# A change to a kernel

A Trainium2 kernel in raw Bass. Each change is traced through the code before it is run; then its result is given, and at the end why.

## The inputs

From the reference program:

~~~python
kernel_name = 'mk_gnn_preln_d2_gnn_r8_7b115a'
~~~

The reference program's inputs, by name, type and shape:

~~~text
x: float32 [12500, 128]
src: int32 [212500]
dst: int32 [212500]
edge_type_8: int32 [212500]
L0_gnn_W_rel: float32 [8, 128, 128]
L0_gnn_W_self: float32 [128, 128]
L0_gnn_b_conv: float32 [128]
L0_gnn_ln1_g: float32 [128]
L0_gnn_ln1_b: float32 [128]
L0_gnn_ln2_g: float32 [128]
L0_gnn_ln2_b: float32 [128]
L0_gnn_W1: float32 [128, 512]
L0_gnn_b1: float32 [512]
L0_gnn_W2: float32 [512, 128]
L0_gnn_b2: float32 [128]
L1_gnn_coeffs_t: float32 [3]
L1_gnn_lin_weight: float32 [3, 128, 128]
L1_gnn_lin_bias: float32 [3, 128]
L1_gnn_att_src: float32 [3, 1, 4, 32]
L1_gnn_att_dst: float32 [3, 1, 4, 32]
~~~

## The kernel

This version passes the check below. Parts that the changes do not touch are left out, as marked.

~~~python
import concourse.bass as bass
import numpy as np
from concourse import mybir
from contextlib import ExitStack
P = 128
N, E, D, R, H = 12500, 212500, 128, 8, 512
HEADS, HC = 4, 32
BLOCKS = -(-N // P)
TAIL_ROWS = N - (BLOCKS - 1) * P
CHUNKS = 16
GROUP = CHUNKS * P
GROUPS = -(-E // GROUP)
# ... lines 13 to 15 left out
WIDE = 14
# ... lines 17 to 21 left out
XT = D + HEADS
HD = HC + 1
RUNS = 4
MAIN = GROUPS - 1
SLOTS = 4
QUAD = 4
SHIFT = 2
QUADS = -(-(BLOCKS + SHIFT) // QUAD)
# ... lines 30 to 36 stand in the diff
LAST = E - (GROUPS - 1) * GROUP
EARLY = 8
EARLY_STEP = 2 * SLOTS
EARLY_FIRST = EARLY_STEP + SLOTS * LAG - 1
EARLY_GROUPS = range(EARLY_FIRST, EARLY_FIRST + EARLY * EARLY_STEP, EARLY_STEP)
PIECES = CHUNKS // QUAD
STAGES = 5
EVEN = (GROUPS - 1) // 16 * 16
assert AHEAD - 1 == (MAIN - 3) // SLOTS - LAG and (BLOCKS + SHIFT) % QUAD == 0 and BLOCKS % WIDE == 0 and FIRST_TURN + -(-2 * CHUNKS // TURNS) <= WIDE and BLOCKS % BATCH == 0 and GROUPS % SLOTS == 0 and BLOCKS % 2 == 0 and (MAIN - 3) % SLOTS == 0
# ... lines 46 to 52 left out
class Chain:
    def __init__(self, eng, sem, base=0):
        self.eng, self.sem, self.base, self.n = eng, sem, base, 0
    def step(self, ins):
        self.beside(ins)
        self.wait()
    def beside(self, ins):
        self.n += 1
        ins.then_inc(self.sem, 1)
    def wait(self):
        self.eng.wait_ge(self.sem, self.base + self.n)
class Attention:
    def __init__(self, sem, kind):
# ... lines 66 to 71 left out
        self.node_ps = sem(f"{kind}_node_ps")
        self.fade_asked = sem(f"{kind}_fade_asked")
        self.fade_ready = sem(f"{kind}_fade_ready")
        self.z_ready = sem(f"{kind}_z_ready")
# ... lines 76 to 81 stand in the diff
    def __init__(self, sem):
        self.sem = sem
    def __call__(self, eng):
        eng.sem_inc(self.sem, 1)
RSQRT_STEPS = 4 + 3 * NEWTON
# ... lines 87 to 96 left out
STATS_STEPS = 2 + RSQRT_STEPS + 1
def stats_steps(nc, chain, stop, rows, stats, mv, var, tmp, rstd, shift):
    v = nc.vector
    n = len(rows)
    stop(chain.eng)
    for j, row in enumerate(rows[:-1]):
        v.bn_stats(stats[:, j, :], row)
    chain.step(v.bn_stats(stats[:, n - 1, :], rows[-1]))
    stop(chain.eng)
    for j in range(n - 1):
        v.bn_aggr(mv[:, j, :], stats[:, j, :])
    chain.step(v.bn_aggr(mv[:, n - 1, :], stats[:, n - 1, :]))
    rsqrt_steps(nc, chain, rstd, mv[:, :, 1], tmp, var)
    chain.step(v.scalar_tensor_tensor(shift, mv[:, :, 0], -1.0, rstd, ALU.mult, ALU.mult))
def build(nc, x, src, dst, typ, W_rel, W_self, b_conv, g1, b1n, g2, b2n, W1, b1, W2, b2,
# ... lines 112 to 116 left out
    early_rows = dram("early_rows", (EARLY, P, CHUNKS, D))
    ctx = ExitStack()
    with ctx:
        sb = lambda name, shape, dt=f32: ctx.enter_context(nc.sbuf_tensor(name, shape, dt))
        pb = lambda name, shape, dt=f32: ctx.enter_context(nc.psum_tensor(name, shape, dt))
        sem = lambda name: ctx.enter_context(nc.semaphore(name))
# ... lines 123 to 156 left out
        early_idx = sb("early_idx", [P, EARLY, CHUNKS], u32)
        early_typ = sb("early_typ", [P, EARLY, CHUNKS])
        early_raw = sb("early_raw", [P, 2, QUAD, D])
# ... lines 160 to 172 left out
        A, Y, X = (sb(name, [P, QUAD, D]) for name in ("A", "Y", "X"))
# ... lines 174 to 178 left out
        G = sb("G", [P, SLOTS, CHUNKS, XT])
        onehot = sb("onehot", [P, CHUNKS, P])
        M = sb("M", [P, CHUNKS, HEADS, HD])
# ... lines 182 to 184 left out
        Z = sb("Z", [P, 5, HEADS])
# ... lines 186 to 199 left out
        g_flat = G[:, :, :, :].rearrange("p s a b -> p (s a b)")
        o_flat = onehot[:, :, :].rearrange("p a b -> p (a b)")
        m_flat = M[:, :, :, :].rearrange("p c h k -> p (c h k)")
# ... lines 203 to 246 left out
        early_flat = G[:, SLOTS - 1, :, :].rearrange("p c k -> p (c k)")
        early_sum, w_rel = early_flat[:, 0:R * D], early_flat[:, R * D:2 * R * D]
        stage = [early_raw[:, k, :, :] for k in range(2)] + [A[:, :, :], Y[:, :, :], X[:, :, :]]
# ... lines 250 to 261 left out
        h_norm, h_ready, hT_ps, hT_sb, xw_ps, xwB_ps, xwA_sb, xwB_sb = (sem(n) for n in (
            "h_norm", "h_ready", "hT_ps", "hT_sb", "xw_ps", "xwB_ps", "xwA_sb", "xwB_sb"))
        s_store = [sem(f"s_store{k}") for k in range(STORES)]
        tables_ready = [sem("tables_ready0"), sem("tables_ready1")]
# ... lines 266 to 273 stand in the diff
        c_dense = sem("c_dense")
        agg_set, self_rows, self_t, self_sb, self_ps, self_done = (sem(n) for n in (
            "agg_set", "self_rows", "self_t", "self_sb", "self_ps", "self_done"))
        s_xt, s_mid, s_back, mid_ready, dense_over = (sem(n) for n in ("s_xt", "s_mid", "s_back", "mid_ready", "dense_over"))
# ... lines 278 to 283 left out
        groups, listed = Attention(sem, "group"), Attention(sem, "listed")
        rest_free, rest_idx, rest_gathered = sem("rest_free"), sem("rest_idx"), sem("rest_gathered")
        fin_done, s_out, c_fin = sem("fin_done"), sem("s_out"), sem("c_fin")
        def early_of(n):
            return n // 2 if n // 2 < EARLY else None
# ... lines 289 to 293 left out
        dve_stop, pe_stop, sp_stop, pool_stop, act_stop = (Stops(sem(f"{n}_stop")) for n in ("dve", "pe", "sp", "pool", "act"))
# ... lines 295 to 298 left out
        def load_rest(eng, i):
            ways = eng.value_load(rest[0:1, 2, bass.ds(i, 1)], min_val=1, max_val=BLOCKS * RUNS)
            passes = eng.value_load(rest[0:1, 3, bass.ds(i, 1)], min_val=0, max_val=GROUPS * BLOCKS * RUNS)
            return ways, passes
# ... lines 303 to 317 left out
        def _(sp):
# ... lines 319 to 323 left out
            lo, hi = EARLY_STEP * GROUP, (EARLY + 1) * EARLY_STEP * GROUP
            for tile, arr in ((early_idx[:, :, :].bitcast(i32), src), (early_typ[:, :, :].bitcast(i32), typ)):
                sp.dma_start(tile, arr[lo:hi].rearrange("(m k p c) -> k p m c", k=EARLY_STEP, p=P, c=CHUNKS)[EARLY_STEP - 1, :, :, :]).then_inc(early_set, 16)
# ... lines 327 to 356 left out
            def load_rows(m, piece):
                k = m * PIECES + piece
                if k > 1:
                    sp.wait_ge(hot_used, (k - 1) * 2 * QUAD)
                sp.dma_start(early_raw[:, k % 2, :, :], early_rows[m, :, piece * QUAD:(piece + 1) * QUAD, :]).then_inc(rows_ready[k % 2], 16)
            def load_weights(m):
                sp.wait_ge(agg_done, EARLY_GROUPS[m] - SLOTS + 1)
# ... lines 364 to 371 stand in the diff
                store_xt(n, first_of(n))
                if n % 2 == 0:
# ... lines 374 to 379 stand in the diff
                else:
                    store_quad(n, first_of(n))
                if n == 0:
# ... lines 383 to 413 left out
        def _(pool):
# ... lines 415 to 453 left out
            def gather(table, s, width, done):
                for c in range(CHUNKS):
                    g.indirect_dma_start(out=G[:, s, c, 0:width], out_offset=None, in_=table,
                                         in_offset=bass.IndirectOffsetOnAxis(ap=idx[:, s, c:c + 1], axis=0)).then_inc(done, 16)
            pool.wait_ge(early_set, 32)
# ... lines 459 to 469 left out
            for i in range(EARLY * 4):
# ... lines 471 to 473 left out
            keep_rows(EARLY * 4 - 1)
# ... lines 475 to 484 left out
            for gr in range(SLOTS, MAIN):
                first_gather(gr, gr % SLOTS)
            pool.wait_ge(idx_ready[0], MAIN + 1)
            pool.wait_ge(agg_done, MAIN - SLOTS + 1)
            pool_stop(pool)
            gather(rel_table, MAIN % SLOTS, D, again_gathered)
            pool.wait_ge(s_plan, 2)
            n = load_count(pool)
            with pool.Fori(0, n) as i:
# ... lines 494 to 496 left out
                gather(rel_table, MAIN % SLOTS, D, again_gathered)
# ... lines 498 to 501 left out
            with pool.Fori(0, n) as i:
                pool.wait_ge(rest_idx, i + 1)
                pool.wait_ge(rest_free, i + 1)
                pool_stop(pool)
                gather(xt_table, MAIN % SLOTS, XT, rest_gathered)
            def att_gather(gr, s, first=False):
# ... lines 508 to 513 stand in the diff
                gather(xt_table, s, XT, gathered[1][s])
            for s in range(SLOTS):
                att_gather(s, s, True)
            with pool.Fori(0, (MAIN - SLOTS) // SLOTS) as i:
                for s in range(SLOTS):
                    att_gather(i * SLOTS + s + SLOTS, s)
            for gr in range((MAIN // SLOTS) * SLOTS, MAIN):
                att_gather(gr, gr % SLOTS)
        @block.scalar
        def _(act):
# ... lines 524 to 561 left out
            def norm(b, s):
                a.activation(hs[:, s, :], x_res[:, bass.ds(b, 1), :].rearrange("p a d -> p (a d)"), ACT.Relu,
                             bias=shift_all[:, bass.ds(b, 1)], scale=rstd_all[:, bass.ds(b, 1)]).then_inc(h_ready, 1)
# ... lines 565 to 577 left out
            for i in range(ROUNDS):
                for j in range(WIDE):
# ... lines 580 to 584 left out
                    if j == BATCH:
                        a.activation(agg[:, i * WIDE:(i + 1) * WIDE, :], rows[:, 0:1, :].to_broadcast([P, WIDE, D]), ACT.Copy).then_inc(agg_set, 1)
# ... lines 587 to 595 left out
            def norm_rows(n, in_rows, k, func, done):
                act.wait_ge(n_ready[k], n + 1)
                act_stop(act)
                for j in range(QUAD):
                    a.activation(A[:, j, :], in_rows(j), func, bias=shift3[k][:, j:j + 1], scale=rstd3[k][:, j:j + 1]).then_inc(done, 1)
            def row_of(tile, lo, j):
                return tile[:, bass.ds(lo + j, 1), :].rearrange("p a d -> p (a d)")
            def first_norm(n, lo):
                norm_rows(n, lambda j: row_of(agg, lo, j), 0, ACT.Identity, norm1_done)
                for j in range(QUAD):
                    a.activation(Y[:, j, :], row_of(x_res, lo, j), ACT.Relu,
                                 bias=shift_all[:, bass.ds(lo + j, 1)], scale=rstd_all[:, bass.ds(lo + j, 1)]).then_inc(input_done, 1)
# ... lines 608 to 613 left out
            def forward(n):
                norm_rows(n, lambda j: Y[:, j, :], 1, ACT.Identity, norm2_done)
                turned(n, 0)
                if not isinstance(n, int) or n:
                    act.wait_ge(s_xt, n * 16)
                for c in range(H // P):
                    act.wait_ge(up_ps, n * (H // P) + c + 1)
                    a.activation(hid[:, c % 2, :], banks[1 - c % 2][:, :], ACT.Gelu, bias=b1col[:, c:c + 1]).then_inc(up_sb, 1)
# ... lines 622 to 628 left out
            def self_scalar(m, count):
                for j in range(count):
                    a.activation(self_row[:, j, :], row_of(x_res, m * QUAD, j), ACT.Relu,
                                 bias=shift_all[:, bass.ds(m * QUAD + j, 1)], scale=rstd_all[:, bass.ds(m * QUAD + j, 1)]).then_inc(self_rows, 1)
                act.wait_ge(self_t, m + 1)
                a.copy(self_col[:, 0:count * P], banks[0][:, 0:count * P]).then_inc(self_sb, 1)
            def early_rows_scalar(m, piece):
                k = m * PIECES + piece
                act.wait_ge(early_norm, k + 1)
                for j in range(QUAD):
                    c = piece * QUAD + j
                    a.activation(early_raw[:, k % 2, j, :], early_raw[:, k % 2, j, :], ACT.Relu,
                                 bias=early_shift[:, c:c + 1], scale=early_rstd[:, c:c + 1]).then_inc(early_ready, 1)
            def early_sum_scalar(m):
                act.wait_ge(hot_used, (m + 1) * 2 * CHUNKS)
                for h in range(2):
                    a.copy(early_sum[:, h * 4 * D:(h + 1) * 4 * D], banks[2 + 2 * h][:, :]).then_inc(early_sb, 1)
            def repeat_indices(repeated):
                with act.Fori(0, repeated) as i:
                    group = load_rest_group(act, i + 1)
                    act.wait_ge(again_gathered, i * (16 * CHUNKS) + 16 * CHUNKS)
                    act_stop(act)
                    a.copy(idx[:, MAIN % SLOTS, :], idx_all[:, bass.ds(group, 1), :].rearrange("p a c -> p (a c)")).then_inc(again_idx, 1)
            def quad_scalar(n, lo, last, own, m=None):
                if not last:
                    idx_of(n, 0)
                if own:
                    if not isinstance(n, int) or n:
                        act.wait_ge(s_xt, n * 16)
                    self_scalar(n, QUAD)
# ... lines 659 to 684 stand in the diff
            n = load_redo_count(act)
            with act.Fori(0, n) as i:
                quad_scalar(i + AHEAD, load_redo(act, i), True, False)
            repeated = load_count(act)
# ... lines 689 to 695 stand in the diff
                act.wait_ge(kind.fade_asked, n + 1)
                a.activation(fade[:, k, :, :], fade_arg[:, :, :], ACT.Exp).then_inc(kind.fade_ready, 1)
                act.wait_ge(kind.z_ready, n + 1)
                if kind is groups and (not isinstance(n, int) or n):
                    act.wait_ge(kind.sum_ps, n)
# ... lines 701 to 706 stand in the diff
                act_stop(act)
                a.copy(idx[:, MAIN % SLOTS, :], idx_all[:, bass.ds(group, 1), :].rearrange("p a c -> p (a c)")).then_inc(rest_idx, 1)
            n = load_count(act)
            listed_index(0, 1)
            act.wait_ge(dense_over, 1)
            a.activation(S, ident4[:, :, :].rearrange("p (o h) e -> p o (h e)", o=1)[:, :, 0:XT].to_broadcast([P, BLOCKS + 1, XT]), ACT.Copy,
                         scale=0.0).then_inc(state_set, 1)
# ... lines 714 to 733 stand in the diff
            ch = Chain(dve, c_dve)
            def block_stats(i, j):
                v.bn_stats(stats[:, j, :], x_res[:, bass.ds(i * WIDE + j, 1), :].rearrange("p a d -> p (a d)"))
            def rsqrt_head(c):
# ... lines 738 to 754 left out
            dve_stop(dve)
# ... lines 756 to 768 left out
            def more_stats(i, j):
                base = i * WIDE_STEPS + WIDE_STEPS
                if j < 4:
                    lo, hi = (0, 4, 8, 12, WIDE)[j:j + 2]
                    if j == 0:
                        dve.wait_ge(s_x[i + 1], 16 * (WIDE // BATCH + (1 if i + 2 == ROUNDS else 0)))
                        dve_stop(dve)
                    for k in range(lo, hi - 1):
                        block_stats(i + 1, k)
                    ins = v.bn_stats(stats[:, hi - 1, :], x_res[:, bass.ds((i + 1) * WIDE + hi - 1, 1), :].rearrange("p a d -> p (a d)"))
                    if j == 3:
                        Chain(dve, c_dve, base).beside(ins)
                if j == 4:
                    dve.wait_ge(c_dve, base + 1)
                    dve_stop(dve)
                if j in (4, 5):
                    for k in range((j - 4) * (WIDE // 2), (j - 3) * (WIDE // 2)):
                        ins = v.bn_aggr(mv[:, k, :], stats[:, k, :])
                    Chain(dve, c_dve, base).beside(ins)
                if j == 6:
                    dve.wait_ge(c_dve, base + 3)
                    dve_stop(dve)
                    rsqrt_head(Chain(dve, c_dve, base + 3))
                if j in (7, 8, 9):
                    rsqrt_newton(Chain(dve, c_dve, base + 7 + 4 * (j - 7)))
                if j == 10:
                    norm_columns(Chain(dve, c_dve, base + 7 + 4 * NEWTON), i + 1)
            dve.sem_inc(xwA_sb, 2)
            def turned(b, s, turns):
                dve.wait_ge(hT_ps, b + 1)
                dve_stop(dve)
                for n, k in enumerate(turns):
                    piece = banks[7 * s][:, P + n * GROUPS:P + (n + 1) * GROUPS]
                    ins = v.tensor_copy((idx_all[:, 0:GROUPS, :] if k < CHUNKS else dst16[:, :, :]).rearrange("p g c -> p c g")[:, k % CHUNKS, :], piece)
                    if k == 2 * CHUNKS - 1:
                        ins.then_inc(idx_set, 1)
# ... lines 805 to 809 left out
            def low_round(i, j, turns, more, last):
                if not last:
# ... lines 812 to 824 left out
            ch = Chain(dve, c_plan)
# ... lines 826 to 847 left out
            c = Chain(dve, c_prep)
# ... lines 849 to 860 left out
            c.beside(v.tensor_scalar(spanc[:, 11:12], iotap[0:GROUPS, :], float(MAIN), None, ALU.is_equal))
# ... lines 862 to 880 left out
            c.beside(v.memset(nkey_all[:, MAIN:, :], 0.0))
# ... lines 882 to 919 left out
            def add_sums(c, n, g, first, k):
                dve.wait_ge(agg_done, n + 1)
                dve_stop(dve)
# ... lines 923 to 926 left out
            pick_group(Chain(dve, c_group), 0, 0)
            pick_group(Chain(dve, c_group, 1), 1, 1)
            ch = Chain(dve, c_plan, ch.n)
# ... lines 930 to 936 left out
            for k in range(2):
                for hd in range(HEADS):
                    ch.beside(v.tensor_copy(a8[hd * HC:(hd + 1) * HC, D + k * HEADS + hd:D + k * HEADS + hd + 1],
                                            acomb[hd * HC:(hd + 1) * HC, k:k + 1]))
# ... lines 941 to 948 left out
            def norm_stats(c, k, row):
                stats_steps(nc, c, dve_stop, [row(j) for j in range(QUAD)], stats, mv[:, 0:QUAD, :], var[:, 0:QUAD], tmp[:, 0:QUAD],
# ... lines 951 to 953 left out
            quad_chain = lambda n, done: Chain(dve, c_dense, n * DENSE + done)
            DENSE = STATS_STEPS * 3 + 7
            def quad_first(n, lo):
                norm_stats(quad_chain(n, 0), 0, lambda j: row_of(agg, lo + j))
            def quad_affine(n):
                c = quad_chain(n, STATS_STEPS)
                dve.wait_ge(norm1_done, n * QUAD + QUAD)
                dve_stop(dve)
                c.step(v.tensor_tensor(A[:, :, :], A[:, :, :], rows_ps(0), ALU.mult))
                v.tensor_tensor(A[:, :, :], A[:, :, :], rows_ps(1), ALU.add).then_inc(affine_done, 1)
            def quad_second(n, lo):
                c = quad_chain(n, STATS_STEPS + 1)
# ... lines 966 to 969 left out
                dve_stop(dve)
# ... lines 971 to 974 left out
            def quad_third(n):
                c = quad_chain(n, STATS_STEPS * 2 + 4)
                dve.wait_ge(down_ps, n + 1)
                dve_stop(dve)
# ... lines 979 to 981 left out
            def quad_out(n, lo):
                c = quad_chain(n, STATS_STEPS * 3 + 5)
                dve.wait_ge(xt_ps, n + 1)
                dve_stop(dve)
# ... lines 986 to 992 left out
                assert c.n == 2 and DENSE == STATS_STEPS * 3 + 5 + c.n
            def group_step(g, k, more):
                c = Chain(dve, c_group, g * 3 + (1 if isinstance(g, int) and g == MAIN - 1 else 2))
                add_sums(c, g, g, load_block(dve, g), k)
                if more and g + 2 in EARLY_GROUPS:
                    c.n += 1
                    dve.sem_inc(c_group, 1)
                    dve.sem_inc(oh_ready, 1)
# ... lines 1001 to 1007 stand in the diff
            def early_rows_stats(m, piece):
# ... lines 1009 to 1015 stand in the diff
                for i in range(2 * QUAD * piece, 2 * QUAD * (piece + 1)):
                    h = i % 2
                    if i > 1:
                        dve.wait_ge(hot_used, m * 2 * CHUNKS + i - 1)
                    v.tensor_tensor(hots[h], iota1[:, :].rearrange("p (o e) -> p o e", o=1).to_broadcast([P, 4, P]),
                                    early_key[:, i // 2, 4 * h:4 * h + 4].rearrange("p (r o) -> p r o", o=1).to_broadcast([P, 4, P]), ALU.is_equal).then_inc(hot_ready, 1)
            def self_add(m, count):
                dve.wait_ge(self_ps, m + 1)
                dve_stop(dve)
# ... lines 1025 to 1027 left out
            v.tensor_copy(early_typ[:, :, :], early_typ[:, :, :].bitcast(i32)).then_inc(early_typed, 1)
            dve.wait_ge(early_typed, 1)
            dve.wait_ge(agg_set, ROUNDS)
            for gr in range(LAG * SLOTS):
                group_step(gr, gr % 2, True)
            def add_listed():
                base, RPASS, RHEAD = MAIN * 3, 15, 2
                n = load_count(dve)
                with dve.Fori(0, n) as i:
                    group = load_rest_group(dve, i)
                    ways, passes = load_rest(dve, i)
                    c = Chain(dve, c_group, passes * RPASS + i * RHEAD + base)
                    pick = lambda tile: tile[:, bass.ds(group, 1)]
                    dve_stop(dve)
                    c.beside(v.memset(place[:, :], 0.0))
                    c.step(v.tensor_scalar(rel0[:, :], row_of(dst16, group), pick(base_all), -(P - 1) / 2, ALU.subtract, ALU.add))
                    dve_stop(dve)
                    with dve.Fori(0, ways) as u:
                        c = Chain(dve, c_group, (passes + u) * RPASS + i * RHEAD + (base + RHEAD))
# ... lines 1047 to 1050 left out
                        dve_stop(dve)
# ... lines 1052 to 1058 left out
                        add_sums(c, passes + u + MAIN, group, first, 1)
# ... lines 1060 to 1066 left out
            def turn_tables():
                dve.wait_ge(idx_ready[0], MAIN + 1)
                v.scalar_tensor_tensor(nkey_all[:, :, :], run_all[:, :, :], float(RUNS), nkey_all[:, :, :], ALU.is_lt, ALU.mult).then_inc(c_prep, 1)
                v.tensor_scalar(idx_all[:, :, :], idx_all[:, :, :], 3, None, ALU.arith_shift_right).then_inc(idx_turned, 1)
            def quad_vector(n):
                g = n * SLOTS + LAG * SLOTS
                last = n == AHEAD - 1
                m = early_of(n)
                group_step(g, 0, True)
                self_add(n, QUAD)
# ... lines 1077 to 1107 stand in the diff
            with dve.Fori(0, n) as i:
                lo = load_redo(dve, i)
                m = i + AHEAD
                quad_first(m, lo)
# ... lines 1112 to 1132 left out
            def scores(kind, c, s, k, landed):
                c0 = c.n
                dve.wait_ge(*landed)
                dve_stop(dve)
                c.step(v.tensor_tensor(cand, G[:, s, :, D:XT].rearrange("p c (o h) -> p o h c", o=1).to_broadcast([P, RUNS, HEADS, CHUNKS]),
# ... lines 1138 to 1141 left out
            def nodes(kind, c, n, g, first):
# ... lines 1143 to 1149 left out
                dve_stop(dve)
# ... lines 1151 to 1163 left out
            def edges(kind, c, n, s, k, late):
                c0 = c.n
                dve.wait_ge(kind.node_ps, n + 1)
                dve_stop(dve)
# ... lines 1168 to 1171 left out
                c.step(v.tensor_tensor(z[:, :, :], G[:, s, :, D:XT], edge[:, :, HEADS:], ALU.add))
# ... lines 1173 to 1182 left out
                dve_stop(dve)
                for lo, hi in zip(SLICES, SLICES[1:]):
                    v.tensor_tensor(M[:, lo:hi, :, 0:HC], G[:, s, lo:hi, 0:D].rearrange("p c (h k) -> p c h k", h=HEADS),
                                    banks[7][:, lo * HEADS:hi * HEADS].rearrange("p (c h o) -> p c h o", h=HEADS, o=1).to_broadcast([P, hi - lo, HEADS, HC]),
                                    ALU.mult).then_inc(kind.msg_ready, 1)
            def merge(kind, c, n, g, first, k):
# ... lines 1189 to 1191 left out
                dve_stop(dve)
                both = S[:, bass.ds(first, 2), :].rearrange("p b (h k) -> p (b h) k", h=HEADS)
                c.step(v.tensor_tensor(both, both, fade[:, k, :, :].rearrange("p w (h o) -> p (w h) o", o=1).to_broadcast([P, 2 * HEADS, HD]), ALU.mult))
# ... lines 1195 to 1199 left out
            at = lambda gr: Chain(dve, c_att, gr * PASS + START)
# ... lines 1201 to 1205 left out
            with dve.Fori(0, n) as i:
                group = load_rest_group(dve, i)
                ways, passes = load_rest(dve, i)
                c = Chain(dve, c_list, passes * RPASS + i * RHEAD)
                pick = lambda tile: tile[:, bass.ds(group, 1)]
                dve_stop(dve)
                c.beside(v.memset(place[:, :], 0.0))
                c.step(v.tensor_scalar(rel0[:, :], row_of(dst16, group), pick(base_all), -(P - 1) / 2, ALU.subtract, ALU.add))
                dve_stop(dve)
                with dve.Fori(0, ways) as u:
                    c = Chain(dve, c_list, (passes + u) * RPASS + i * RHEAD + RHEAD)
# ... lines 1217 to 1220 left out
                    dve_stop(dve)
# ... lines 1222 to 1230 left out
                    m = passes + u
                    slot = MAIN % SLOTS
                    prepare(listed, c, nkey[:, :], runs[:, :], 1)
                    scores(listed, c, slot, 1, (rest_gathered, i * (16 * CHUNKS) + 16 * CHUNKS))
                    nodes(listed, c, m, group, first)
                    edges(listed, c, m, slot, 1, lambda: None)
                    dve.wait_ge(state_set, 1)
                    merge(listed, c, m, group, first, 1)
# ... lines 1239 to 1245 left out
            c = Chain(dve, c_att)
            for gr in range(2):
                prepare(groups, c, row_of(nkey_all, gr), row_of(run_all, gr), gr % 2)
            scores(groups, c, 0, 0, (gathered[1][0], 16 * CHUNKS))
            assert c.n == START
            def finish(n, lo, tile, stored):
                f = S[:, bass.ds(lo, QUAD), :].rearrange("p b (h k) -> p b h k", h=HEADS)
                c = Chain(dve, c_fin, n * 3)
                if stored is not None:
                    dve.wait_ge(s_out, stored)
                dve_stop(dve)
                c.step(v.tensor_scalar(inv[:, :, :], f[:, :, :, HC:HD].rearrange("p b h o -> p b (h o)"), 1e-16, None, ALU.add))
                c.step(v.reciprocal(inv[:, :, :], inv[:, :, :]))
                c.step(v.tensor_tensor(tile[:, :, :].rearrange("p b (h k) -> p b h k", h=HEADS), f[:, :, :, 0:HC],
                                       inv[:, :, :].rearrange("p b (h o) -> p b h o", o=1).to_broadcast([P, QUAD, HEADS, HC]), ALU.mult))
                v.tensor_tensor(tile[:, :, :], tile[:, :, :], x_res[:, bass.ds(lo, QUAD), :], ALU.add).then_inc(fin_done, 1)
            def round_of(c, gr, s, k, first, last, landed, done=None):
                nodes(groups, c, gr, gr, first)
                if done is not None:
# ... lines 1265 to 1273 left out
            def four_rounds(i, done):
                last = load_block(dve, i * SLOTS)
                for s in range(SLOTS):
# ... lines 1277 to 1283 left out
                    last = first
# ... lines 1285 to 1288 left out
            with dve.Fori(LAG + 1, (MAIN - 3) // SLOTS) as i:
                four_rounds(i, i - LAG)
            for gr in (MAIN - 2, MAIN - 1):
                c = Chain(dve, c_att, gr * PASS + START - MISSED - (STEPS["prep"] if gr == MAIN - 1 else 0))
                last, first = load_block(dve, gr - 1), load_block(dve, gr)
                round_of(c, gr, gr % SLOTS, gr % 2, first, last,
                         (gathered[1][(gr + 1) % SLOTS], 16 * CHUNKS * ((gr + 1) // SLOTS + 1)) if gr + 1 < MAIN else None,
                         AHEAD - 1 if gr == MAIN - 1 else None)
            merge(groups, c, MAIN - 1, MAIN - 1, first, (MAIN - 1) % 2)
# ... lines 1298 to 1302 left out
        def _(pe):
# ... lines 1304 to 1306 left out
            pe_stop(pe)
            def turn_rows(b, s, turns):
                pe.wait_ge(h_ready, b + 1)
                if turns:
                    pe.wait_ge(edges_ready, 4)
                    pe_stop(pe)
# ... lines 1313 to 1336 left out
            pe_stop(pe)
# ... lines 1338 to 1351 left out
            def add_edges(n, s, k, landed):
                pe.wait_ge(*landed)
                pe.wait_ge(oh_ready, n + 1)
                pe_stop(pe)
                for c in range(CHUNKS):
                    ins = t.matmul(banks[5 + k][:, 0:D], picks[k][:, c, :], G[:, s, c, 0:D], start=(c == 0), stop=(c == CHUNKS - 1))
                ins.then_inc(agg_done, 1)
            for g in range(2):
                add_edges(g, g, g % 2, (gathered[0][g], 16 * CHUNKS))
            pe.wait_ge(s_setdve, 5)
            pe_stop(pe)
            t.matmul(banks[4][:, 0:XT + HEADS], wcomb, a8, start=True, stop=True)
            t.matmul(banks[4][:, XT + HEADS:2 * (XT + HEADS)], bcomb[:, 0:1].to_broadcast([P, P]), a8, start=True, stop=True)
            for c in range(H // P):
                ins = t.matmul(banks[4][:, 2 * (XT + HEADS) + c:2 * (XT + HEADS) + c + 1], w1[:, c * P:(c + 1) * P], cols[:, 1:2], start=True, stop=True)
            ins.then_inc(s_setpe, 1)
            pe.wait_ge(s_setdve, 6)
            for g in range(2, SLOTS):
                add_edges(g, g, g % 2, (gathered[0][g], 16 * CHUNKS))
            with pe.Fori(1, LAG) as i:
                for s in range(SLOTS):
                    add_edges(i * SLOTS + s, s, s % 2, (gathered[0][s], i * (16 * CHUNKS) + 16 * CHUNKS))
            def flip(done, count):
                pe.wait_ge(done, count)
                pe_stop(pe)
                for j in range(QUAD):
                    ins = t.transpose(banks[0][:, j * P:(j + 1) * P], A[:, j, :], ident[:, :])
                ins.then_inc(t_ps, 1)
            def up(c):
                t.matmul(banks[1 - c % 2][:, :], w1[:, c * P:(c + 1) * P], tT, start=True, stop=True).then_inc(up_ps, 1)
            def down(n, c):
                pe.wait_ge(up_sb, n * (H // P) + c + 1)
                for j in range(QUAD):
                    ins = t.matmul(banks[3][:, j * D:(j + 1) * D], hid[:, c % 2, j * P:(j + 1) * P], w2[:, c, :],
                                   start=(c == 0 and j == 0), stop=(c == H // P - 1 and j == QUAD - 1))
                return ins
            def forward(n):
                flip(norm2_done, n * QUAD + QUAD)
                pe.wait_ge(t_sb, n * 2 + 1)
                up(0)
                up(1)
                down(n, 0)
                up(2)
                down(n, 1)
                up(3)
                down(n, 2)
                down(n, 3).then_inc(down_ps, 1)
            def project(n):
                flip(norm3_done, n * QUAD + QUAD)
                pe.wait_ge(t_sb, n * 2 + 2)
                for j in range(QUAD):
                    ins = t.matmul(banks[1 + j // 2 * 2][:, (j % 2) * (XT + HEADS):(j % 2 + 1) * (XT + HEADS)], tT[:, j * P:(j + 1) * P], wx[:, :],
                                   start=True, stop=True)
                ins.then_inc(xt_ps, 1)
            def self_tensor(m, count):
# ... lines 1407 to 1409 left out
                pe_stop(pe)
                for j in range(count):
                    ins = t.transpose(banks[0][:, j * P:(j + 1) * P], self_row[:, j, :], ident[:, :])
                ins.then_inc(self_t, 1)
                pe.wait_ge(self_sb, m + 1)
                pe_stop(pe)
                for j in range(count):
                    ins = t.matmul(banks[1][:, j * D:(j + 1) * D], self_col[:, j * P:(j + 1) * P], w_self, start=True, stop=True)
                ins.then_inc(self_ps, 1)
            def add_listed():
                pe.wait_ge(s_plan, 2)
                n = load_count(pe)
                with pe.Fori(0, n) as i:
                    ways, passes = load_rest(pe, i)
                    with pe.Fori(0, ways) as u:
                        add_edges(passes + u + MAIN, MAIN % SLOTS, 1, (again_gathered, i * (16 * CHUNKS) + 16 * CHUNKS))
            def early_products(m, piece):
                k = m * PIECES + piece
                for c in range(QUAD * piece, QUAD * (piece + 1)):
                    pe.wait_ge(early_ready, m * CHUNKS + c + 1)
                    for h in range(2):
                        pe.wait_ge(hot_ready, m * 2 * CHUNKS + 2 * c + h + 1)
                        ins = t.matmul(banks[2 + 2 * h][:, :], early_raw[:, k % 2, c % QUAD, :], hots[h].rearrange("p r d -> p (r d)"), start=(c == 0), stop=(c == CHUNKS - 1))
                        ins.then_inc(hot_used, 1)
            def early_sums(m, k):
                pe.wait_ge(oh_ready, EARLY_GROUPS[m] + 1)
                pe.wait_ge(early_sb, m * 2 + 2)
                pe.wait_ge(w_back, m * 16 + 16)
                for q in range(R):
                    ins = t.matmul(banks[5 + k][:, 0:D], early_sum[:, q * D:(q + 1) * D], w_rel[:, q * D:(q + 1) * D], start=(q == 0), stop=(q == R - 1))
                ins.then_inc(agg_done, 1)
            def quad_tensor(n):
                m = early_of(n)
                landed = lambda s: (gathered[0][s], landed_of(n * SLOTS + LAG * SLOTS + s))
                g = n * SLOTS + LAG * SLOTS
                add_edges(g, 0, 0, landed(0))
                self_tensor(n, QUAD)
# ... lines 1447 to 1468 stand in the diff
            with pe.Fori(0, n) as i:
                forward(i + AHEAD)
                project(i + AHEAD)
            def maxima(kind, n, k):
                pe.wait_ge(kind.miss_ready, n + 1)
                pe_stop(pe)
# ... lines 1475 to 1477 left out
                pe_stop(pe)
                for j in range(RUNS):
                    for hd in range(HEADS):
                        ins = t.matmul(banks[j][:, hd * P:(hd + 1) * P], top[:, j, hd:hd + 1].to_broadcast([P, P]), ident[:, :],
                                       start=False, stop=(hd == HEADS - 1))
                ins.then_inc(kind.max_ps, 1)
            def turn_miss(kind, n, k):
                for j in range(RUNS):
                    ins = t.transpose(banks[4][:, j * 64:j * 64 + 64].bitcast(bf16), miss[:, k, j, :], ident4[:, 0, :])
                ins.then_inc(kind.hit_ps, 1)
            def to_slots(kind, n):
                pe.wait_ge(kind.hit_sb, n + 1)
                pe.wait_ge(kind.node_ready, n + 1)
                pe_stop(pe)
                for j in range(RUNS):
                    ins = t.matmul(banks[5][:, j * 2 * HEADS:(j + 1) * 2 * HEADS], hit[:, j, :], Z[:, 1:3, :].rearrange("p a h -> p (a h)"), start=True, stop=True)
                ins.then_inc(kind.node_ps, 1)
            def sums(kind, n):
                pe.wait_ge(kind.pick_ready, n + 1)
                pe.wait_ge(kind.wcol_ready, n + 1)
                pe_stop(pe)
# ... lines 1499 to 1504 stand in the diff
            def round_of(gr, k, more):
                to_slots(groups, gr)
                if more:
                    maxima(groups, gr + 1, 1 - k)
                    turn_miss(groups, gr + 1, 1 - k)
                sums(groups, gr)
            pe.wait_ge(s_plan, 2)
            n = load_count(pe)
            with pe.Fori(0, n) as i:
                ways, passes = load_rest(pe, i)
                with pe.Fori(0, ways) as u:
                    m = passes + u
                    maxima(listed, m, 1)
                    turn_miss(listed, m, 1)
                    to_slots(listed, m)
                    sums(listed, m)
            maxima(groups, 0, 0)
            turn_miss(groups, 0, 0)
            round_of(0, 0, True)
            with pe.Fori(0, (MAIN - 3) // SLOTS) as i:
                for s in range(SLOTS):
                    round_of(i * SLOTS + s + 1, (s + 1) % 2, True)
            for gr in (MAIN - 2, MAIN - 1):
                round_of(gr, gr % 2, gr + 1 < MAIN)
# ... lines 1529 to 1546 left out
~~~

## The check

Each version is built for the chip and then run in the instruction-level simulator with its race detector on. The run must end, and the outputs must be finite and agree with the reference within bounds. A version can fail by a data race, a semaphore race, a deadlock, NaN or inf, wrong values, a read of memory that it has not written, or a refusal by the build. The simulator fills memory that was never written with NaN and refuses most reads of bytes that still belong to an earlier tile.

## Change 1, to the kernel above

~~~diff
--- before.py
+++ after.py
@@ -30,7 +30,8 @@
 LAG = 2
 AHEAD = GROUPS // SLOTS - LAG
 BIG = float(2.0 ** 100)
-SLICES = (0, 2, 8, CHUNKS)
+SLICES = (0, 2, 7, 12)
+ACT_FROM = SLICES[-1]
 EPS = 1e-5
 MAGIC = float(0x5F3759DF)
 NEWTON = 3
@@ -76,6 +77,7 @@
         self.w_ready = sem(f"{kind}_w_ready")
         self.wcol_ready = sem(f"{kind}_wcol_ready")
         self.msg_ready = sem(f"{kind}_msg_ready")
+        self.tail_ready = sem(f"{kind}_tail_ready")
         self.pick_ready = sem(f"{kind}_pick_ready")
         self.sum_ps = sem(f"{kind}_sum_ps")
 class Stops:
@@ -266,8 +268,8 @@
         idx_ready = [sem("idx_ready0"), sem("idx_ready1")]
         gathered = [[sem(f"gathered{k}_{i}") for i in range(SLOTS)] for k in range(2)]
         oh_ready, agg_done, c_group = (sem(n) for n in ("oh_ready", "agg_done", "c_group"))
-        early_set, early_typed, w_back, c_early, early_norm, early_ready, hot_ready, hot_used, early_sb = (sem(n) for n in (
-            "early_set", "early_typed", "w_back", "c_early", "early_norm", "early_ready", "hot_ready", "hot_used", "early_sb"))
+        early_set, early_typed, w_back, c_early, c_keys, early_norm, early_ready, hot_ready, hot_used, early_sb = (sem(n) for n in (
+            "early_set", "early_typed", "w_back", "c_early", "c_keys", "early_norm", "early_ready", "hot_ready", "hot_used", "early_sb"))
         rows_ready = [sem(f"rows_ready{k}") for k in range(2)]
         stage_in, stage_out = ([sem(f"{n}{k}") for k in range(STAGES)] for n in ("stage_in", "stage_out"))
         again_free, again_idx, again_gathered = sem("again_free"), sem("again_idx"), sem("again_gathered")
@@ -364,8 +366,10 @@
                 sp.dma_start(w_rel.rearrange("p (r e) -> p r e", r=R), W_rel.rearrange("r d e -> d r e")).then_inc(w_back, 16)
             def store_quad_early(n, m):
                 if n % 2 == 0:
-                    for piece in range(3):
-                        load_rows(m, piece)
+                    load_rows(m, 1)
+                    load_rows(m, 2)
+                elif m + 1 < EARLY:
+                    load_rows(m + 1, 0)
                 store_mid(n, first_of(n))
                 if n % 2 == 0:
                     load_rows(m, 3)
@@ -374,6 +378,7 @@
                     load_weights(m)
             for k in range(STAGES):
                 sp.wait_ge(stage_out[k], 16 * len(range(k, EARLY * 4, STAGES)))
+            load_rows(0, 0)
             for n in range(AHEAD):
                 if n // 2 < EARLY:
                     store_quad_early(n, n // 2)
@@ -508,6 +513,7 @@
                 pool.wait_ge(idx_ready[1], gr + 1)
                 if not first:
                     pool.wait_ge(groups.msg_ready, (gr - SLOTS) * 3 + 3)
+                    pool.wait_ge(groups.tail_ready, gr - SLOTS + 1)
                 elif s == MAIN % SLOTS:
                     pool.wait_ge(rest_free, n + 1)
                 pool_stop(pool)
@@ -659,26 +665,29 @@
                     if last:
                         self_scalar(n + 1, BLOCKS - AHEAD * QUAD)
                 first_norm(n, lo)
-                if m is not None:
-                    early_rows_scalar(m, n % 2 * 3)
+                if m == 0 and n == 0:
+                    early_rows_scalar(0, 0)
                 if not last:
                     idx_of(n, 1)
-                if m is not None and n % 2 == 0:
-                    early_rows_scalar(m, 1)
                 first_gelu(n)
                 if not last:
                     idx_of(n, 2)
+                forward(n)
+                if m is not None and n % 2 == 0:
+                    early_rows_scalar(m, 1)
+                    early_rows_scalar(m, 2)
                 if m is not None and n % 2:
-                    early_sum_scalar(m)
-                forward(n)
+                    early_rows_scalar(m, 3)
+                    if m + 1 < EARLY:
+                        early_rows_scalar(m + 1, 0)
                 if last and isinstance(n, int):
                     act.wait_ge(s_plan, 2)
                     repeat_indices(load_count(act))
                 if not last:
                     idx_of(n, 3)
-                if m is not None and n % 2 == 0:
-                    early_rows_scalar(m, 2)
                 third_norm(n)
+                if m is not None and n % 2:
+                    early_sum_scalar(m)
             for n in range(AHEAD - 1):
                 quad_scalar(n, first_of(n), False, True, early_of(n))
             quad_scalar(AHEAD - 1, first_of(AHEAD - 1), True, True)
@@ -689,7 +698,7 @@
             act.wait_ge(again_gathered, repeated * (16 * CHUNKS) + 16 * CHUNKS)
             act.wait_ge(idx_turned, 1)
             first_indices(1, range(MAIN % SLOTS))
-            def att_scalar(kind, n, k):
+            def att_scalar(kind, n, k, s):
                 act.wait_ge(kind.hit_ps, n + 1)
                 a.activation(hit[:, :, :].rearrange("p j d -> p (j d)"), banks[4][:, 0:RUNS * P // 2].bitcast(bf16),
                              ACT.Copy, bias=1.0, scale=1.0 / BIG).then_inc(kind.hit_sb, 1)
@@ -701,6 +710,12 @@
                 act_stop(act)
                 a.activation(banks[7][:, 0:CHUNKS * HEADS], z[:, :, :].rearrange("p c h -> p (c h)"), ACT.Exp).then_inc(kind.w_ready, 1)
                 a.activation(M[:, :, :, HC:HD].rearrange("p c h o -> p c (h o)"), z[:, :, :], ACT.Exp).then_inc(kind.wcol_ready, 1)
+                act.wait_ge(kind.wcol_ready, n + 1)
+                act_stop(act)
+                for c in range(ACT_FROM, CHUNKS):
+                    for hd in range(HEADS):
+                        ins = a.activation(M[:, c, hd, 0:HC], G[:, s, c, hd * HC:(hd + 1) * HC], ACT.Copy, scale=M[:, c, hd, HC:HD])
+                ins.then_inc(kind.tail_ready, 1)
             def listed_index(i, free):
                 group = load_rest_group(act, i)
                 act.wait_ge(rest_free, free)
@@ -714,20 +729,20 @@
             with act.Fori(0, n) as i:
                 ways, passes = load_rest(act, i)
                 with act.Fori(0, ways) as u:
-                    att_scalar(listed, passes + u, 1)
+                    att_scalar(listed, passes + u, 1, MAIN % SLOTS)
                 listed_index(i + 1, i + 2)
             act.wait_ge(rest_idx, n + 1)
             act_stop(act)
             first_indices(1, range(MAIN % SLOTS, SLOTS))
-            att_scalar(groups, 0, 0)
+            att_scalar(groups, 0, 0, 0)
             next_indices(1, 0, 0, 16 * CHUNKS)
             with act.Fori(0, (MAIN - 3) // SLOTS) as i:
                 for s in range(SLOTS):
                     gr = i * SLOTS + s + 1
-                    att_scalar(groups, gr, (s + 1) % 2)
+                    att_scalar(groups, gr, (s + 1) % 2, (s + 1) % SLOTS)
                     next_indices(1, gr, (s + 1) % SLOTS, i * (16 * CHUNKS) + 16 * CHUNKS * (1 + (s + 1) // SLOTS))
             for gr in (MAIN - 2, MAIN - 1):
-                att_scalar(groups, gr, gr % 2)
+                att_scalar(groups, gr, gr % 2, gr % SLOTS)
         @block.vector
         def _(dve):
             v = nc.vector
@@ -1001,7 +1016,7 @@
                 elif more:
                     pick_group(c, g + 2, k)
             def early_keys(m):
-                c = Chain(dve, c_early, m * (STATS_STEPS * PIECES + 2))
+                c = Chain(dve, c_keys, m * 2)
                 c.step(v.tensor_tensor(early_key, early_typ[:, m, :].rearrange("p (c o) -> p c o", o=1).to_broadcast([P, CHUNKS, R]),
                                        iota[:, 0:R].rearrange("p (o r) -> p o r", o=1).to_broadcast([P, CHUNKS, R]), ALU.is_equal))
                 c.step(v.tensor_tensor(early_key, early_key, nkey_all[:, EARLY_GROUPS[m], :].rearrange("p (c o) -> p c o", o=1).to_broadcast([P, CHUNKS, R]), ALU.mult))
@@ -1009,7 +1024,7 @@
                 k = m * PIECES + piece
                 of = slice(piece * QUAD, (piece + 1) * QUAD)
                 dve.wait_ge(rows_ready[k % 2], k // 2 * 16 + 16)
-                stats_steps(nc, Chain(dve, c_early, m * (STATS_STEPS * PIECES + 2) + 2 + piece * STATS_STEPS), dve_stop, [early_raw[:, k % 2, j, :] for j in range(QUAD)],
+                stats_steps(nc, Chain(dve, c_early, k * STATS_STEPS), dve_stop, [early_raw[:, k % 2, j, :] for j in range(QUAD)],
                             early_stats[:, of, :], early_mv[:, of, :], early_var[:, of], early_tmp[:, of], early_rstd[:, of], early_shift[:, of])
                 dve.sem_inc(early_norm, 1)
             def early_hots(m, piece):
@@ -1077,31 +1092,39 @@
                 if last:
                     self_add(n + 1, BLOCKS - AHEAD * QUAD)
                 quad_first(n, first_of(n))
-                if m is not None and n % 2 == 0:
-                    early_keys(m)
-                    early_rows_stats(m, 0)
-                if m is not None and n % 2:
-                    early_hots(m, 2)
-                    early_rows_stats(m, 3)
+                if n == 0:
+                    early_keys(0)
+                    early_rows_stats(0, 0)
                 group_step(g + 1, 1, not last)
                 if m is not None:
-                    early_hots(m, n % 2 * 3)
-                if m is not None and n % 2 == 0:
-                    early_rows_stats(m, 1)
+                    early_hots(m, n % 2 * 2)
                 quad_affine(n)
                 group_step(g + 2, 0, not last)
                 quad_second(n, first_of(n))
+                if m is None and not last:
+                    group_step(g + 3, 1, True)
+                if m is not None and n % 2 == 0:
+                    early_rows_stats(m, 1)
+                    early_rows_stats(m, 2)
+                if m is not None and n % 2:
+                    early_rows_stats(m, 3)
+                    if m + 1 < EARLY:
+                        early_rows_stats(m + 1, 0)
                 if last:
                     add_listed()
-                else:
-                    group_step(g + 3, 1, True)
-                if m is not None and n % 2 == 0:
-                    early_hots(m, 1)
-                    early_rows_stats(m, 2)
                 quad_third(n)
                 if last:
                     turn_tables()
+                if m is not None and n % 2 == 0:
+                    group_step(g + 3, 1, True)
+                    early_hots(m, 1)
+                if m is not None and n % 2:
+                    early_hots(m, 3)
                 quad_out(n, first_of(n))
+                if m is not None and n % 2:
+                    group_step(g + 3, 1, True)
+                    if m + 1 < EARLY:
+                        early_keys(m + 1)
             for n in range(AHEAD):
                 quad_vector(n)
             n = load_redo_count(dve)
@@ -1447,22 +1470,20 @@
                 if isinstance(n, int) and n == AHEAD - 1:
                     pe.wait_ge(self_done, n + 1)
                     self_tensor(n + 1, BLOCKS - AHEAD * QUAD)
-                if m is not None and n % 2:
-                    early_products(m, 2)
                 for s in range(1, SLOTS - 1):
                     add_edges(g + s, s, s % 2, landed(s))
                     if m is not None and s == 1:
-                        early_products(m, n % 2 * 3)
+                        early_products(m, n % 2 * 2)
                 forward(n)
                 if isinstance(n, int) and n == AHEAD - 1:
                     add_listed()
-                elif m is not None and n % 2:
+                elif m is None or n % 2 == 0:
+                    add_edges(g + SLOTS - 1, SLOTS - 1, 1, landed(SLOTS - 1))
+                if m is not None:
+                    early_products(m, 1 + n % 2 * 2)
+                project(n)
+                if m is not None and n % 2:
                     early_sums(m, 1)
-                else:
-                    add_edges(g + SLOTS - 1, SLOTS - 1, 1, landed(SLOTS - 1))
-                if m is not None and n % 2 == 0:
-                    early_products(m, 1)
-                project(n)
             for n in range(AHEAD):
                 quad_tensor(n)
             n = load_redo_count(pe)
@@ -1499,6 +1520,9 @@
                 for c in range(CHUNKS):
                     if c in SLICES[:-1]:
                         pe.wait_ge(kind.msg_ready, n * 3 + SLICES.index(c) + 1)
+                        pe_stop(pe)
+                    if c == ACT_FROM:
+                        pe.wait_ge(kind.tail_ready, n + 1)
                         pe_stop(pe)
                     ins = t.matmul(banks[6][:, 0:XT], onehot[:, c, :], M[:, c, :, :].rearrange("p h k -> p (h k)"), start=(c == 0), stop=(c == CHUNKS - 1))
                 ins.then_inc(kind.sum_ps, 1)
~~~

### Trace

1. Hunks in the diff's order.
- Constants: `SLICES = (0, 2, 7, 12)`, new `ACT_FROM` = 12.
- `Attention`: new semaphore `tail_ready`, one per kind.
- Semaphores: new `c_keys`.
- SP: `load_rows` calls moved, `load_rows(0, 0)` before the loop; `early_raw`, `rows_ready`, `hot_used`.
- Pool: `att_gather` also waits `tail_ready`; G slots.
- ACT quads: `early_rows_scalar` and `early_sum_scalar` moved; banks 2 and 4, `early_sum` in G slot 3.
- ACT attention: 16 extra activations from G into M chunks 12..15; callers pass the slot.
- DVE: `early_keys` counts on `c_keys`, stats on `c_early` at `k * STATS_STEPS`; hots, stats and `group_step(g + 3)` moved.
- PE quads: products and `early_sums` moved; banks 2, 4, 6.
- PE `sums`: one more wait at chunk 12.

2. Constants: GROUPS = 104, MAIN = 103, BLOCKS = 98, AHEAD = 24, MAIN % SLOTS = 3. EARLY_FIRST = 8 + 8 - 1 = 15, so early groups are 15, 23, ..., 71. With g = 4n + 8, group 15 is g + 3 of n = 1, and m = 7 ends at n = 15 < 24.

3. Message counts. DVE's `zip(SLICES, SLICES[1:])` gives (0,2), (2,7), (7,12): three increments. PE waits at c = 0, 2, 7 for 3n+1, 3n+2, 3n+3, and at c = 12 for `tail_ready` n + 1. Pool's `(gr - SLOTS) * 3 + 3` still means all three. ACT covers 12..15, so all 16 chunks of M are written.

4. Are the new activations legal? Input `G[:, s, c, hd*HC:(hd+1)*HC]` is [P, 32] in SBUF, output [P, 32] in M, scale `M[:, c, hd, HC:HD]` is [P, 1] fp32. The Trainium skill's ScalarE page gives ACTIVATE a per-partition scale pointer, `func(scale * in + bias)`. All start addresses are 4-byte multiples. Whether the builder has a special rule for Copy with a pointer scale is not printed; nothing on the page refuses it. Every s passed is a Python integer.

5. Does ACT read its own weights stale? The column write does `.then_inc(kind.wcol_ready, 1)`, and ACT then waits `kind.wcol_ready, n + 1` before the tail. That is a completion wait, so the same-engine read is ordered. Only the last tail activation increments `tail_ready`; the PSUM page of the Trainium skill calls the ScalarE queue strict FIFO, and the last increment is attached to an engine instruction.

6. Is G landed when ACT reads it? DVE waits `landed` in `scores`, reads the slot in `edges`, and ACT has waited `z_ready` n + 1 before. The slots agree: gr = 4i + s + 1 uses (s + 1) % 4; gr 101 and 102 use 1 and 2; listed uses 3.

7. Can Pool overwrite G under the tail? Group gr waits `tail_ready` at gr - 4 + 1, so gr = 4 waits for group 0's tail. For slot 3 after listed work, Pool waits `rest_free`; `merge(listed, ...)` follows the PE sum, which waited `tail_ready`. The exact `rest_free` line and merge's wait are left out; DVE's program puts `merge` at the end of each printed pass.

8. Can the tail overwrite M while PE reads the previous group? For groups ACT waits `sum_ps` n before writing the column, and the tail follows. For listed, DVE's merge precedes the next pass's `z_ready`. No new circle: ACT's tail needs only its own `wcol_ready`, and PE `sums(gr)` needs only that tail plus what it needed before.

9. Row loads, k = 4m + piece, wait 8(k - 1). SP order is k = 0 before the loop, then even n: 1, 2, middle store, 3; odd n: next 0. At n = 0: k = 1 needs nothing, k = 2 needs 8 (piece 0 used), k = 3 needs 16. At n = 1: k = 4 needs 24, through piece 2. In general the buffer k % 2 was last used by k - 2, which that count covers. The consuming order on DVE and ACT is also 0; 1, 2; 3, 0, so `early_norm`, `early_ready` and `c_early` stay in k order.

10. Does an even quad deadlock? At n = 0 DVE makes keys and stats 0, `group_step(9)`, hots 0. PE does edges 8, 9, then products 0; ACT supplied rows 0 after `first_norm`. `hot_used` reaches 8, SP loads k = 2. DVE after `quad_second` does stats 1 and 2, ACT after `forward` normalizes both. PE finishes `forward`, adds group 11 (key from `group_step(9)`), and waits for hots 1. DVE passes `quad_third` on `down_ps`, `group_step(11)` on agg_done 12, then issues hots 1. PE uses them with rows 1 ready, then projects; `quad_out` comes after. The chain closes.

11. And an odd quad? n = 1, g = 12: products 2 use rows made at n = 0. SP then loads k = 4. DVE takes stats 3 and 4 before `quad_third`; ACT's rows 3 and 4 follow `forward`, before `third_norm`. PE products 3 wait hots 3, issued after `quad_third`. PE projects using ACT's `third_norm`, ACT then copies banks 2 and 4 at `hot_used` 32, and `early_sums` waits `early_sb` 2. DVE's `group_step(15)` comes after `quad_out` and waits agg_done 16. No earlier printed DVE or ACT line waits for 16. The body of `idx_of(n, 3)` is left out, so its wait cannot be inspected.

12. Are early sums overwritten late or early? `early_sum` lies in slot 3, words 0..1023, and `w_rel` in 1024..2047, under 16 * 132 = 2112. `load_weights(0)` waits agg_done 12, group 11 finished. Products for the next m start banks 2 and 4 only after PE's `early_sums(m)` waited for both copies. During the longer life of banks 2 and 4, the printed forward and project write banks 0, 1 and 3. Bank 6 is reused by `early_sums` after oh_ready 16, given in `group_step(13)` after its `add_sums`.

13. `early_key` and hots reuse: does `early_keys(m + 1)` overwrite a key still read? It follows `group_step(g + 3)`, whose agg_done comes after products 3, which waited every hot of m. The same edge frees both hots before i = 0, 1 of the next m, which have no wait. `c_keys` advances 2 per m, and `c.step` waits before use. nkey_all is altered only by `turn_tables` at n = 23.

14. Scalars `early_shift` and `early_rstd`, piece 0 of m + 1: DVE writes after `rows_ready`, whose load waited `hot_used` 8(4m + 3), so ACT's piece 0 of m is consumed. The guards `m + 1 < EARLY` agree on SP, ACT and DVE at n = 15. For n = 16..22 `group_step(g + 3)` stands once, in the `m is None and not last` branch; even and odd early quads have it once too. PE issues group g + 3 once in each case, and n = 23 keeps `add_listed`.

15. Weighing: counts, buffer reuse and the wait graph close on the printed lines. The riskiest new access is ACT's read of G with its write to M; `pe.wait_ge(kind.tail_ready, n + 1)` and Pool's `tail_ready` wait close it. Residual doubt is in the left-out index, alias and `rest_free` lines. The forecast is a pass.

Verdict before the run: it passes the check (chance of passing: 82 in 100).

### Result

The version passed the check. It also gave the right result on a Trainium2 chip.

## Why change 1 passed

A near version deadlocked:

~~~text
DeadlockException: Deadlock detected!
simulate(): machine quiescent with 18 timeline(s) still parked — deadlock:
  Core 0: DVE waits for an instruction of its own.
  The program has branches, so an instruction said to be still to come may never run.
  Core 0: DVE is stuck at I-11498 (EventSemaphore, just before kernel.py:109): c_early (Sem152) is 67 and must be >= 69. DVE I-11502 (BNStatsAggregate, kernel.py:110) would add 1, but comes 4 instructions after this wait, on the same engine; 460 more instructions would add to it.
  Core 0: PL is stuck at I-1889 (EventSemaphore, just before kernel.py:461): idx_ready0 (Sem136) is 19 and must be >= 20. ACT I-7355 (TensorCopy, kernel.py:598) would 
~~~

From that version to this one:

~~~diff
--- before.py
+++ after.py
@@ -269,6 +269,6 @@
         gathered = [[sem(f"gathered{k}_{i}") for i in range(SLOTS)] for k in range(2)]
         oh_ready, agg_done, c_group = (sem(n) for n in ("oh_ready", "agg_done", "c_group"))
-        early_set, early_typed, w_back, c_early, early_norm, early_ready, hot_ready, hot_used, early_sb = (sem(n) for n in (
-            "early_set", "early_typed", "w_back", "c_early", "early_norm", "early_ready", "hot_ready", "hot_used", "early_sb"))
+        early_set, early_typed, w_back, c_early, c_keys, early_norm, early_ready, hot_ready, hot_used, early_sb = (sem(n) for n in (
+            "early_set", "early_typed", "w_back", "c_early", "c_keys", "early_norm", "early_ready", "hot_ready", "hot_used", "early_sb"))
         rows_ready = [sem(f"rows_ready{k}") for k in range(2)]
         stage_in, stage_out = ([sem(f"{n}{k}") for k in range(STAGES)] for n in ("stage_in", "stage_out"))
@@ -1017,5 +1017,5 @@
                     pick_group(c, g + 2, k)
             def early_keys(m):
-                c = Chain(dve, c_early, m * (STATS_STEPS * PIECES + 2))
+                c = Chain(dve, c_keys, m * 2)
                 c.step(v.tensor_tensor(early_key, early_typ[:, m, :].rearrange("p (c o) -> p c o", o=1).to_broadcast([P, CHUNKS, R]),
                                        iota[:, 0:R].rearrange("p (o r) -> p o r", o=1).to_broadcast([P, CHUNKS, R]), ALU.is_equal))
@@ -1025,5 +1025,5 @@
                 of = slice(piece * QUAD, (piece + 1) * QUAD)
                 dve.wait_ge(rows_ready[k % 2], k // 2 * 16 + 16)
-                stats_steps(nc, Chain(dve, c_early, m * (STATS_STEPS * PIECES + 2) + 2 + piece * STATS_STEPS), dve_stop, [early_raw[:, k % 2, j, :] for j in range(QUAD)],
+                stats_steps(nc, Chain(dve, c_early, k * STATS_STEPS), dve_stop, [early_raw[:, k % 2, j, :] for j in range(QUAD)],
                             early_stats[:, of, :], early_mv[:, of, :], early_var[:, of], early_tmp[:, of], early_rstd[:, of], early_shift[:, of])
                 dve.sem_inc(early_norm, 1)
~~~

The change moves `early_rows_stats(m + 1, 0)` into odd quads, while `early_keys(m + 1)` comes at the end of the same quad, so the statistics now precede the keys. `Chain` waits for an absolute value, `self.base + self.n`, so the base of each `Chain` that waits must equal the increments already issued.

`STATS_STEPS` is 2 + 13 + 1 = 16, with `RSQRT_STEPS` = 4 + 3 * 3. In the near version keys and statistics share `c_early`, with m taking 66. After `m` = 0 the count is 66. The statistics of piece 0 of `m` = 1 start at base 66 + 2 = 68, although the two key steps have not run. The first step raises the count to 67 and waits for 69, which is the message's pair. DVE's own later `BNStatsAggregate` cannot pass that wait. Pool's wait on `idx_ready0` is likely a consequence.

In this version `Chain(dve, c_early, k * STATS_STEPS)` counts only statistics, issued in the order of k: for k = 4 the count is 64, the first step gives 65 and the wait is for 65. `Chain(dve, c_keys, m * 2)` counts keys alone. The rule comes from the code and is confirmed by the message.

The trace in hindsight. The forecast was right. Steps 9 and 13 touch the deciding point: statistics run in the order of k, and "`c_keys` advances 2 per m". Neither computes a base of `c_early` against its count, 64 at k = 4, and the last step names another access as riskiest.



Step 4 left open a builder rule for Copy with a pointer scale; the build accepted it. Steps 7 and 8 rest partly on the left-out `rest_free` and merge waits, and step 11 on the left-out body of `idx_of`. The run found no race or deadlock there, and the chip gave the right result.

To carry over. When a change reorders two blocks that wait on fixed bases of one shared semaphore, recount the increments issued before each block in the new order, or check that each block has its own counter with matching bases.
